# Packed constant loads, an earlier first scan, and a final layernorm apply shared between ScalarE and VectorE

A Trainium2 kernel in raw Bass, reviewed for correctness before it was run.

## The reference

~~~python
import numpy as np
import jax
import jax.numpy as jnp
def _softmax(x, axis=-1):
    return jax.nn.softmax(x, axis=axis)
def _gelu(x):
    return jax.nn.gelu(x, approximate=True)
def _silu(x):
    return jax.nn.silu(x)
def _sigmoid(x):
    return jax.nn.sigmoid(x)
def _layernorm(x, axis=-1, eps=1e-05):
    m = jnp.mean(x, axis=axis, keepdims=True)
    v = jnp.var(x, axis=axis, keepdims=True)
    return (x - m) / jnp.sqrt(v + eps)
def _scatter_add(tgt, idx, src, axis=0):
    return tgt.at[idx].add(src)
def _segment_sum(src, seg, n):
    return jax.ops.segment_sum(src, seg, n)
kernel_name = 'mk_seq_postln_d1_jaxref_r8_ca8631'
def setup_inputs(seed: int=0):
    np.random.seed(seed)
    _w = jnp.asarray
    def _L0_attn_setup():
        import jax, jax.numpy as jnp
        from jax import lax
        import numpy as np
        D = 128
        H = 16
        DK = D // 2 // H
        DV = D // H
        GATE_NORM = 16.0
        SCALE = DK ** (-0.5)
        EPS = 1e-05
        def _split_heads(x, dh):
            B, L, _ = x.shape
            return x.reshape(B, L, H, dh).transpose(0, 2, 1, 3)
        def _gla_scan(q, k, v, log_gate):
            B = q.shape[0]
            qt = jnp.moveaxis(q, 2, 0)
            kt = jnp.moveaxis(k, 2, 0)
            vt = jnp.moveaxis(v, 2, 0)
            gt = jnp.exp(jnp.moveaxis(log_gate, 2, 0))
            def step(state, inp):
                qq, kk, vv, gg = inp
                state = state * gg[..., None] + kk[..., :, None] * vv[..., None, :]
                out = jnp.einsum('bhd,bhde->bhe', qq, state)
                return (state, out)
            init = jnp.zeros((B, H, DK, DV), dtype=q.dtype)
            _, outs = lax.scan(step, init, (qt, kt, vt, gt))
            return jnp.moveaxis(outs, 0, 2)
        key = jax.random.key(seed)
        ks = jax.random.split(key, 10)
        s = 0.02
        return {'inputs': jax.random.normal(ks[0], (4, 512, D), dtype=jnp.float32), 'Wq': jax.random.normal(ks[1], (D, D // 2), dtype=jnp.float32) * s, 'Wk': jax.random.normal(ks[2], (D, D // 2), dtype=jnp.float32) * s, 'Wg1': jax.random.normal(ks[3], (D, 16), dtype=jnp.float32) * s, 'Wg2': jax.random.normal(ks[4], (16, D // 2), dtype=jnp.float32) * s, 'Wv': jax.random.normal(ks[5], (D, D), dtype=jnp.float32) * s, 'Wg': jax.random.normal(ks[6], (D, D), dtype=jnp.float32) * s, 'bg': jax.random.normal(ks[7], (D,), dtype=jnp.float32) * s, 'Wo': jax.random.normal(ks[8], (D, D), dtype=jnp.float32) * s}
    _L0_attn_in = _L0_attn_setup()
    def _L0_ffn_setup():
        import jax, jax.numpy as jnp
        import numpy as np
        K = 2
        key = jax.random.key(seed)
        k1, k2, k3, k4 = jax.random.split(key, 4)
        B, S, D, E, F = (2, 128, 128, 8, 512)
        x = jax.random.normal(k1, (B, S, D), dtype=jnp.float32)
        gate_w = jax.random.normal(k2, (E, D), dtype=jnp.float32) * (1.0 / np.sqrt(D))
        w1 = jax.random.normal(k3, (E, D, F), dtype=jnp.float32) * (1.0 / np.sqrt(D))
        w2 = jax.random.normal(k4, (E, F, D), dtype=jnp.float32) * (1.0 / np.sqrt(F))
        return {'x': x, 'gate_w': gate_w, 'w1': w1, 'w2': w2}
    _L0_ffn_in = _L0_ffn_setup()
    _d = {'L0_attn_inputs': _L0_attn_in['inputs'], 'L0_attn_Wq': _L0_attn_in['Wq'], 'L0_attn_Wk': _L0_attn_in['Wk'], 'L0_attn_Wg1': _L0_attn_in['Wg1'], 'L0_attn_Wg2': _L0_attn_in['Wg2'], 'L0_attn_Wv': _L0_attn_in['Wv'], 'L0_attn_Wg': _L0_attn_in['Wg'], 'L0_attn_bg': _L0_attn_in['bg'], 'L0_attn_Wo': _L0_attn_in['Wo'], 'L0_ffn_gate_w': _L0_ffn_in['gate_w'], 'L0_ffn_w1': _L0_ffn_in['w1'], 'L0_ffn_w2': _L0_ffn_in['w2']}
    _x0 = _d['L0_attn_inputs']
    _d['L0_attn_inputs'] = jax.random.normal(jax.random.fold_in(jax.random.key(seed), 1), (32, 256, 128), dtype=_x0.dtype)
    del _x0
    return _d
def reference(L0_attn_inputs, L0_attn_Wq, L0_attn_Wk, L0_attn_Wg1, L0_attn_Wg2, L0_attn_Wv, L0_attn_Wg, L0_attn_bg, L0_attn_Wo, L0_ffn_gate_w, L0_ffn_w1, L0_ffn_w2):
    def _L0_attn_ref(inputs, Wq, Wk, Wg1, Wg2, Wv, Wg, bg, Wo):
        import jax, jax.numpy as jnp
        from jax import lax
        import numpy as np
        D = 128
        H = 16
        DK = D // 2 // H
        DV = D // H
        GATE_NORM = 16.0
        SCALE = DK ** (-0.5)
        EPS = 1e-05
        def _split_heads(x, dh):
            B, L, _ = x.shape
            return x.reshape(B, L, H, dh).transpose(0, 2, 1, 3)
        def _gla_scan(q, k, v, log_gate):
            B = q.shape[0]
            qt = jnp.moveaxis(q, 2, 0)
            kt = jnp.moveaxis(k, 2, 0)
            vt = jnp.moveaxis(v, 2, 0)
            gt = jnp.exp(jnp.moveaxis(log_gate, 2, 0))
            def step(state, inp):
                qq, kk, vv, gg = inp
                state = state * gg[..., None] + kk[..., :, None] * vv[..., None, :]
                out = jnp.einsum('bhd,bhde->bhe', qq, state)
                return (state, out)
            init = jnp.zeros((B, H, DK, DV), dtype=q.dtype)
            _, outs = lax.scan(step, init, (qt, kt, vt, gt))
            return jnp.moveaxis(outs, 0, 2)
        B, L, _ = inputs.shape
        q = _split_heads(inputs @ Wq, DK)
        k = _split_heads(inputs @ Wk * SCALE, DK)
        kg = _split_heads(inputs @ Wg1 @ Wg2, DK)
        v = _split_heads(inputs @ Wv, DV)
        gate = jax.nn.silu(inputs @ Wg + bg)
        log_gate = jax.nn.log_sigmoid(kg) / GATE_NORM
        o = _gla_scan(q, k, v, log_gate)
        mu = jnp.mean(o, axis=-1, keepdims=True)
        var = jnp.var(o, axis=-1, keepdims=True)
        o = (o - mu) * lax.rsqrt(var + EPS)
        o = o.transpose(0, 2, 1, 3).reshape(B, L, D)
        return gate * o @ Wo
    def _L0_ffn_ref(x, gate_w, w1, w2):
        import jax, jax.numpy as jnp
        import numpy as np
        K = 2
        D = x.shape[-1]
        xt = x.reshape(-1, D)
        T = xt.shape[0]
        E = gate_w.shape[0]
        logits = jnp.einsum('td,ed->te', xt, gate_w)
        w_topk, sel = jax.lax.top_k(logits, K)
        w_topk = jax.nn.softmax(w_topk.astype(jnp.float32), axis=-1).astype(x.dtype)
        combine = jnp.zeros((T, E), dtype=x.dtype)
        combine = combine.at[jnp.arange(T)[:, None], sel].add(w_topk)
        h = jax.nn.silu(jnp.einsum('td,edf->tef', xt, w1))
        y = jnp.einsum('tef,efd->ted', h, w2)
        out = jnp.einsum('ted,te->td', y, combine)
        return out.reshape(x.shape)
    x = L0_attn_inputs
    x = _layernorm(x + _L0_attn_ref(x, L0_attn_Wq, L0_attn_Wk, L0_attn_Wg1, L0_attn_Wg2, L0_attn_Wv, L0_attn_Wg, L0_attn_bg, L0_attn_Wo), axis=-1)
    x = _layernorm(x + _L0_ffn_ref(x, L0_ffn_gate_w, L0_ffn_w1, L0_ffn_w2), axis=-1)
    return x
_drawn_inputs = setup_inputs
def setup_inputs(seed=0):
    import zlib
    import numpy as np
    out = dict(_drawn_inputs(seed))
    spreads = {}
    factors = {'L0_attn_Wg1': 34.134, 'L0_attn_Wg2': 31.43, 'L0_attn_bg': 4.259}
    for name, (base, spread) in spreads.items():
        noise = np.random.default_rng([zlib.crc32(name.encode()), seed]).standard_normal(out[name].shape)
        drawn = base * np.exp(spread * noise) if base else spread * noise
        out[name] = jnp.asarray(drawn.astype(out[name].dtype))
    for name, factor in factors.items():
        out[name] = (out[name] * factor).astype(out[name].dtype)
    return out
~~~

## The kernel before

This version passed the check below.

Parts that the change does not touch are left out, as marked.

~~~python
from contextlib import ExitStack
import concourse.bass as bass
import numpy as np
from concourse import mybir
F32 = mybir.dt.float32
F32R = mybir.dt.float32r
BF16 = mybir.dt.bfloat16
I32 = mybir.dt.int32
U32 = mybir.dt.uint32
ALU = mybir.AluOpType
ACT = mybir.ActivationFunctionType
AX = mybir.AxisListType
P = 128
D = 128
H, DK, DV = 16, 4, 8
HK = H * DK
NB, L = 32, 256
TOKENS = NB * L
E, F = 8, 512
FT = F // P
EPS = 1e-5
GATE_NORM = 16.0
UNIT = 512
TL = UNIT // P
UNITS = TOKENS // UNIT
G = 4
TS = 256
ST = TS // P
TILES = (2 * TOKENS - E) // TS + E
REGION = TOKENS + TS
RB = 4
DUMP = E * REGION
ROW = D + 4
F_DEST, F_EXPERT, F_DW, F_W1 = D, D + 1, D + 2, D + 3
NOWHERE = 1.0e6
CG = 4
TT = TOKENS // P
GROUPS = TT // CG
RC = 4
# ... lines 40 to 59 left out
def wait(eng, sem, value):
    if isinstance(value, int) and value <= 0:
        return
    eng.wait_ge(sem, value)
def steps(eng, first, loop_from, loop_to, last, m, body):
    loop_to -= (loop_to - loop_from) % m
    for s in range(first, loop_from):
        body(Step(s // m, s % m, m), s)
    with eng.Fori(loop_from // m, loop_to // m) as i:
        for c in range(m):
            body(Step(i, c, m), None)
    for s in range(loop_to, last + 1):
        body(Step(s // m, s % m, m), s)
def has(s, k, count):
    return s is None or 0 <= s - k < count
def build(nc, x, Wk, Wq, Wg1, Wg2, WvG, Wg, bg, Wo, gate_wT, w1, w2, ident, center, tri, iota8, out):
    with ExitStack() as ctx:
        def sb(name, shape, dt=F32):
            return ctx.enter_context(nc.sbuf_tensor(name, shape, dt))
        def sb_twice(name, rounded, shape):
            with nc.sbuf_tensor(name, shape, F32) as first:
                pass
            return first, sb(rounded, shape, F32R)
        def sem(name):
            return ctx.enter_context(nc.semaphore(name))
        rows = nc.dram_tensor("expert_rows", (DUMP + TS, ROW), F32).ap()
        ybuf = nc.dram_tensor("expert_out", (2 * TOKENS, D), F32).ap()
        ps = ctx.enter_context(nc.psum_tensor("ps", [P, 8, 512], F32))
        kbank, dbank, zbank, qbank = (ps[:, b, :] for b in range(4))
        vbank = (kbank, dbank, qbank, kbank)
        tbank, obank, wbank = ps[:, 4, :], ps[:, 5, :], ps[:, 6, :]
        lbank = ps[:, 7, 0:TL * E]
        pbank = ps[:, 7, 64:64 + TL * E]
        idn = sb("idn", [P, P])
        cen = sb("cen", [P, G, P])
        tri_f = sb("tri_f", [P, 2, P])
        tri_b = sb("tri_b", [P, 2, P], BF16)
        iota_e = sb("iota_e", [P, 4, E])
        WK, WD, WQ, WG, WV = range(5)
        wx = sb("wx", [P, WV + G, P])
        wxp = sb("wxp", [P, 2, WV + G, P], F32R)
        wg1 = sb("wg1", [P, 16])
        wg1t = sb("wg1t", [16, P])
        wg2 = sb("wg2", [16, HK])
        wv = sb("wv", [P, G, 2, H])
        bgc = sb("bgc", [P, 1])
        nbg = sb("nbg", [P, 1])
        eps = sb("eps", [P, 2])
        wo = sb("wo", [P, D])
        gw = sb("gw", [P, E])
        w1s, w1lo = sb_twice("w1s", "w1lo", [P, E, F])
        w1hi = sb("w1hi", [P, E, F], F32R)
        w2s = sb("w2s", [P, E, FT, D])
        xs = sb("xs", [P, 2, TL, D])
        xr = sb("xr", [P, 2, TL, D])
        xt = sb("xt", [P, 2, 2, UNIT], F32R)
# ... lines 116 to 221 left out
        rows_in = [sem(f"rows_in{k}") for k in range(RB)]
        bx_ps, bx_sb, bw_sb = sem("bx_ps"), sem("bx_sb"), sem("bw_sb")
        h_ps, h_sb, yo_ps, yo_sb = (sem(s) for s in ("h_ps", "h_sb", "yo_ps", "yo_sb"))
        fchain, field_read = sem("fchain"), sem("field_read")
        returned = [sem(f"returned{k}") for k in range(RB)]
        y_in = [sem(f"y_in{k}") for k in range(RC)]
        ya_sb, yr_sb, cchain, cln_sb, crs_sb, csh_sb, co_sb = (
            sem(s) for s in ("ya_sb", "yr_sb", "cchain", "cln_sb", "crs_sb", "csh_sb", "co_sb"))
        stored = sem("stored")
        CONSTS = [(wg1[:], Wg1), (wg2[:], Wg2), (wv[:], WvG), (wx[:, WK, 0:HK], Wk), (wx[:, WK, HK:], Wk),
                  (wx[:, WQ, 0:HK], Wq), (wx[:, WQ, HK:], Wq), (wx[:, WG, :], Wg), (bgc[:], bg)]
        MORE = [(idn[:], ident), (tri_f[:], tri), (cen[:], center), (iota_e[:], iota8), (wo[:], Wo),
                (gw[:], gate_wT)]
        SA = (0, 4, UNITS - 2, UNITS + 1, 2)
        SB = (0, 4, TILES - 1, TILES + 1, RB)
        SC = (0, 4, GROUPS, GROUPS - 1, RC)
        block = ctx.enter_context(nc.Block())
        def settle(eng):
            eng.sem_inc(pool_passed if eng is nc.gpsimd else dve_passed, 1)
        @block.sync
        def _(sp):
# ... lines 243 to 255 left out
            for dst, src in CONSTS:
                sp.dma_start(dst, src).then_inc(const_in, 16)
            load_x(Step(0, 1), 1)
            load_xr(Step(0, 0), 0)
            load_xr(Step(0, 1), 1)
            sp.dma_start(w1s[:], w1.rearrange("e d f -> d e f")).then_inc(expert_in, 16)
            for e in range(E):
                sp.dma_start(w2s[:, e], w2[e].rearrange("(t p) d -> p t d", p=P)).then_inc(expert_in, 16)
            sp.wait_ge(setup_pool, 4)
            sp.dma_start(rows[DUMP:DUMP + TS, :].rearrange("(t p) d -> p t d", p=P), padrow[:]).then_inc(dump_in, 16)
# ... lines 266 to 299 left out
        def _(pool):
# ... lines 301 to 307 left out
            def products(s, k):
# ... lines 309 to 311 left out
                for g in range(G):
                    pool.wait_ge(scan_sb, s.n * G + g + 1)
                    nc.gpsimd.tensor_tensor(state[:, s.par, g], qs[:, s.par], state[:, s.par, g],
                                            ALU.mult).then_inc(qst_sb, 1)
            def split_rest(s, k):
                if has(k, 0, UNITS):
                    pool.wait_ge(w1hi_sb, s.n + 1)
                    nc.gpsimd.tensor_tensor(pieces(w1lo[:])[:, bass.ds(s.n, 1), :],
                                            pieces(w1s[:])[:, bass.ds(s.n, 1), :],
                                            pieces(w1hi[:])[:, bass.ds(s.n, 1), :].bitcast(F32), ALU.subtract).then_inc(w1lo_sb, 1)
            def scatter(s, k):
                if not has(k, 0, UNITS):
# ... lines 324 to 353 left out
            def add_up(s, k):
                if not has(k, 0, GROUPS):
                    return
                pool.wait_ge(y_in[s.of(RC)], (s.turns(RC) + 1) * 32)
                nc.gpsimd.tensor_tensor(y0[:, s.of(RC)], y0[:, s.of(RC)], y1[:, s.of(RC)], ALU.add
                                        ).then_inc(ya_sb, 1)
            steps(pool, *SC, add_up)
        @block.scalar
        def _(act):
            for dst, src in MORE:
                act.dma_start(dst, src).then_inc(const_in, 16)
            nc.scalar.preload_act_table_set("natural_log_exp_and_others")
            act.wait_ge(const_in, 16 * (len(CONSTS) + len(MORE)))
            nc.scalar.activation(nbg[:], bgc[:], ACT.Copy, scale=-1.0).then_inc(nbg_sb, 1)
            act.wait_ge(nbg_sb, 1)
            act.wait_ge(setup_dve, 12 + G)
            def copy_xt(s, k):
                if has(k, 0, UNITS):
                    act.wait_ge(xt_ps, s.n + 1)
                    wait(act, v_ps, (s.n - 1) * G)
                    nc.scalar.activation(xt[:, s.par, 0], tbank, ACT.Copy).then_inc(xt_sb, 1)
            def softplus_in(s, k):
                if not has(k, 0, UNITS):
                    return
                act.wait_ge(d_ps, s.n + 1)
                wait(act, dec_sb, s.n)
                nc.scalar.activation(soft[:, 0], dbank, ACT.Abs).then_inc(abs_sb, 1)
                act.wait_ge(z_ps, s.n + 1)
                wait(act, gsig_sb, s.n)
                nc.scalar.activation(soft[:, 1], zbank, ACT.Abs, bias=bgc[:]).then_inc(abs_sb, 1)
            def softplus(s, k):
                if not has(k, 0, UNITS):
                    return
                act.wait_ge(abs_sb, s.n * 2 + 2)
                nc.scalar.activation(soft[:], soft[:], ACT.Exp, scale=-1.0).then_inc(sexp_sb, 1)
                act.wait_ge(sexp_sb, s.n + 1)
                nc.scalar.activation(soft[:], soft[:], ACT.Ln, bias=1.0).then_inc(sln_sb, 1)
            def copy_k(s, k):
                if has(k, 0, UNITS):
                    act.wait_ge(k_ps, s.n + 1)
                    wait(act, kv_sb, (s.n - 1) * G)
                    nc.scalar.activation(ks[:, s.par], kbank, ACT.Copy, scale=DK ** -0.5).then_inc(k_sb, 1)
            def decay_exp(s, k):
                if not has(k, 0, UNITS):
# ... lines 398 to 400 left out
                nc.scalar.activation(dec[:, s.par].rearrange("p (b l) -> p b l", l=L)[:, :, 1:],
                                     soft[:, 0].rearrange("p (b l) -> p b l", l=L)[:, :, 1:],
                                     ACT.Exp, scale=1.0 / GATE_NORM).then_inc(dec_sb, 1)
            def gate_exp(s, k):
                if has(k, 0, UNITS):
                    act.wait_ge(lsz_sb, s.n + 1)
                    wait(act, gate_sb, s.n)
                    nc.scalar.activation(gsig[:], soft[:, 1], ACT.Exp, bias=bgc[:]).then_inc(gsig_sb, 1)
            def copy_q(s, k):
                if has(k, 0, UNITS):
                    act.wait_ge(q_ps, s.n + 1)
                    wait(act, qst_sb, (s.n - 1) * G)
                    nc.scalar.activation(qs[:, s.par], qbank, ACT.Copy).then_inc(q_sb, 1)
            def square(s, k):
                if has(k, 0, UNITS):
                    act.wait_ge(o_ps, s.n + 1)
                    wait(act, on_sb, s.n)
                    nc.scalar.activation(osq[:], obank, ACT.Square).then_inc(osq_sb, 1)
            def root(src, tmp, dst, bias, tmp_sb, dst_sb, n):
                nc.scalar.activation(tmp, src, ACT.Ln, bias=bias).then_inc(tmp_sb, 1)
                act.wait_ge(tmp_sb, n + 1)
                nc.scalar.activation(dst, tmp, ACT.Exp, scale=-0.5).then_inc(dst_sb, 1)
            def head_root(s, k):
                if has(k, 0, UNITS):
# ... lines 425 to 432 left out
            def layer_apply(s, k):
# ... lines 434 to 440 left out
                for t in range(TL):
                    nc.scalar.activation(ys[:, s.par, t, 0:D], wbank[:, t * D:(t + 1) * D], ACT.Identity,
                                         bias=lsh[:, t:t + 1], scale=lrs[:, t:t + 1]).then_inc(y_sb, 1)
            def split_lead(s, k):
                if has(k, 0, UNITS):
                    act.wait_ge(expert_in, 16 * (1 + E))
                    nc.scalar.activation(pieces(w1hi[:])[:, bass.ds(s.n, 1), :], pieces(w1s[:])[:, bass.ds(s.n, 1), :],
                                         ACT.Copy).then_inc(w1hi_sb, 1)
            def copy_yt(s, k):
                if has(k, 0, UNITS):
                    act.wait_ge(y_t, s.n + 1)
                    wait(act, lg_ps, s.n)
                    nc.scalar.activation(yt[:], tbank, ACT.Copy).then_inc(yt_sb, 1)
            def keep_y(s, k):
                if has(k, 0, UNITS):
                    act.wait_ge(y_sb, (s.n + 1) * TL)
                    nc.scalar.activation(yres[:, bass.ds(s.n * TL, TL), :], ys[:, s.par, :, 0:D],
                                         ACT.Copy).then_inc(yres_sb, 1)
            def weight_exp(s, k):
                if has(k, 0, UNITS):
# ... lines 461 to 463 left out
            def row_fields(s, k):
# ... lines 465 to 469 left out
                nc.scalar.activation(ys[:, s.par, :, F_DEST], dest[:, bass.ds(s.n * TL, TL)], ACT.Copy
                                     ).then_inc(dest_sb, 1)
                nc.scalar.activation(ys[:, s.par, :, F_EXPERT], idf[:, :, 0], ACT.Copy).then_inc(ef_sb, 1)
            for stage in (copy_xt, copy_k, softplus_in, copy_q, softplus):
                stage(Step(0, 0), 0)
# ... lines 475 to 503 left out
            def weigh(s, k):
# ... lines 505 to 510 left out
                for t in range(ST):
                    nc.scalar.activation(yo[:, s.of(RB), t, :], ps[:, 5 + s.par, t * D:(t + 1) * D], ACT.Copy,
                                         scale=fw[:, s.of(RB), t:t + 1]).then_inc(yo_sb, 1)
            def bodyb(s, k):
                weigh(s - 2, None if k is None else k - 2)
                silu(s, k)
            steps(act, *SB, bodyb)
            ov = out.rearrange("(t p) d -> p t d", p=P)
            nc.scalar.preload_act_table_set("natural_log_exp_and_others")
            def final_root(s, k):
                if has(k, 0, GROUPS):
                    act.wait_ge(cchain, (s.n + 1) * (2 * CG))
                    wait(act, co_sb, (s.n - 1) * CG)
                    wait(act, crs_sb, s.n)
                    root(cmv[:, s.par, :, 1], cln[:], crs[:, s.par], eps[:, 0:1], cln_sb, crs_sb, s.n)
            def final_apply(s, k):
                if has(k, 0, GROUPS):
                    act.wait_ge(csh_sb, s.n + 1)
                    for t in range(CG):
                        row = yres[:, bass.ds(s.n * CG + t, 1), :].rearrange("p a d -> p (a d)")
                        nc.scalar.activation(row, row, ACT.Identity, bias=csh[:, s.par, t:t + 1],
                                             scale=crs[:, s.par, t:t + 1]).then_inc(co_sb, 1)
            def store(s, k):
                if has(k, 0, GROUPS):
                    act.wait_ge(co_sb, (s.n + 1) * CG)
                    act.dma_start(ov[:, bass.ds(s.n * CG, CG), :], yres[:, bass.ds(s.n * CG, CG), :]
                                  ).then_inc(stored, 16)
            def bodyc(s, k):
                k1, k2 = (None, None) if k is None else (k - 1, k - 2)
                final_root(s, k)
                final_apply(s - 1, k1)
                store(s - 1, k1)
            steps(act, 0, 4, GROUPS, GROUPS, RC, bodyc)
            act.wait_ge(stored, GROUPS * 16)
        @block.tensor
        def _(pe):
            pe.wait_ge(const_in, 16 * (len(CONSTS) + len(MORE)))
            def turn(bank, src, tiles, done):
                for t in range(tiles):
                    mm = nc.tensor.transpose(bank[:, t * P:(t + 1) * P], src(t), idn[:])
                mm.then_inc(done, 1)
            def turn_x(s, k):
                if has(k, 0, UNITS):
                    pe.wait_ge(x_in[s.par], (s.half + 1) * 16)
                    wait(pe, yt_sb, s.n - 2)
                    turn(tbank, lambda t: xs[:, s.par, t, :], TL, xt_ps)
            PARTS = ((0, 0), (1, 0), (0, 1))
            def project(s, bank, w, done):
                for m, (a, b) in enumerate(PARTS):
                    if done is k_ps and m == 2:
                        pe.wait_ge(xrest_sb, s.n + 1)
                    mm = nc.tensor.matmul(bank, wxp[:, a, w, :], xt[:, s.par, b], start=(m == 0), stop=(m == 2))
                mm.then_inc(done, 1)
            def keys(s, k):
                if has(k, 0, UNITS):
# ... lines 566 to 576 left out
            def gate_inputs(s, k):
                if has(k, 0, UNITS):
                    wait(pe, gate_sb, s.n)
                    project(s, zbank, WG, z_ps)
            def values(s, k, g):
                if has(k, 0, UNITS):
                    free = (k_sb, lsd_sb, q_sb, kv_sb)[g]
                    pe.wait_ge(free, s.n * G + 1 if g == 3 else s.n + 1)
                    project(s, vbank[g], WV + g, v_ps)
            def heads(s, k):
# ... lines 587 to 590 left out
                for t in range(TL):
                    for g in range(G):
                        mm = nc.tensor.matmul(obank[:, t * P:(t + 1) * P], state[:, s.par, g, t * P:(t + 1) * P],
                                              cen[:, g, :], start=(g == 0), stop=(g == G - 1))
                mm.then_inc(o_ps, 1)
            def turn_o(s, k):
                if has(k, 0, UNITS):
                    pe.wait_ge(on_sb, s.n + 1)
                    wait(pe, yt_sb, s.n)
                    wait(pe, xrest_sb, s.n + 3 if k is None else min(s.n + 3, UNITS))
                    turn(tbank, lambda t: on[:, s.par, t * P:(t + 1) * P], TL, on_t)
            def residual(s, k):
                if has(k, 0, UNITS):
                    pe.wait_ge(xr_in[s.par], (s.half + 1) * 16)
                    wait(pe, y_sb, s.n * TL)
                    nc.tensor.matmul(wbank, idn[:], xr[:, s.par].rearrange("p t d -> p (t d)"),
                                     start=True, stop=False)
            def project_o(s, k):
                if not has(k, 0, UNITS):
                    return
                pe.wait_ge(go_sb, s.n + 1)
                for t in range(TL):
                    mm = nc.tensor.matmul(wbank[:, t * P:(t + 1) * P], go[:, t * P:(t + 1) * P], wo[:],
                                          start=False, stop=(t == TL - 1))
                mm.then_inc(wo_ps, 1)
            def turn_y(s, k):
                if has(k, 0, UNITS):
                    pe.wait_ge(y_sb, (s.n + 1) * TL)
                    pe.wait_ge(go_sb, s.n + 1)
                    turn(tbank, lambda t: ys[:, s.par, t, 0:D], TL, y_t)
            def logits(s, k):
                if not has(k, 0, UNITS):
                    return
                pe.wait_ge(yt_sb, s.n + 1)
                wait(pe, schain, s.n * 3)
                for t in range(TL):
                    mm = nc.tensor.matmul(lbank[:, t * E:(t + 1) * E], yt[:, t * P:(t + 1) * P], gw[:],
                                          start=True, stop=True)
                mm.then_inc(lg_ps, 1)
            def positions(s, k):
                if not has(k, 0, UNITS):
                    return
                pe.wait_ge(mask_sb, s.n + 1)
# ... lines 634 to 637 left out
                    nc.tensor.matmul(pbank[:, t * E:], tri_b[:, 1, :], m[:, 0:(TL - t) * E],
                                     start=False, stop=False)
                for t in range(TL):
                    mm = nc.tensor.matmul(pbank[:, t * E:(t + 1) * E], tri_b[:, 1, :], carry[:],
                                          start=False, stop=(t == TL - 1))
                mm.then_inc(pos_ps, 1)
            nc.tensor.transpose(tbank[0:16, 0:P], wg1[:], idn[:]).then_inc(wg1t_ps, 1)
            pe.wait_ge(setup_dve, 1)
            nc.tensor.matmul(obank[:, 0:HK], wg1t[:], wg2[:], start=True, stop=True).then_inc(wdec_ps, 1)
            turn_x(Step(0, 0), 0)
            pe.wait_ge(setup_dve, 12 + G)
            for stage in (keys, decays, gate_inputs, queries):
                stage(Step(0, 0), 0)
# ... lines 651 to 670 left out
            pe.wait_ge(carry_sb, UNITS + 1)
            nc.tensor.matmul(obank[:, 0:E], tri_b[:, 1, :], carry[:], start=True, stop=True).then_inc(cnt_ps, 1)
            def turn_rows(s, k):
                if has(k, 0, TILES):
# ... lines 675 to 677 left out
            def hidden(s, k):
# ... lines 679 to 683 left out
                for f in range(FT):
# ... lines 685 to 688 left out
                    if f % 2:
                        mm.then_inc(h_ps, 1)
            def outputs(s, k):
                if not has(k, 0, TILES):
# ... lines 693 to 696 left out
                for t in range(ST):
                    for f in range(FT):
                        mm = nc.tensor.matmul(
                            ps[:, 5 + s.par, t * P:(t + 1) * P], hb[:, s.par, f, t * P:(t + 1) * P],
                            w2s[:, bass.ds(e, 1), f, :].rearrange("p a d -> p (a d)"),
                            start=(f == 0), stop=(f == FT - 1))
                mm.then_inc(yo_ps, 1)
            pe.wait_ge(table_sb, 2)
            turn_rows(Step(0, 0, RB), 0)
# ... lines 706 to 708 left out
                hidden(s, k)
                outputs(s - 1, k1)
            steps(pe, *SB, bodyb)
        @block.vector
        def _(dve):
            v = nc.vector
            dve.wait_ge(const_in, 16 * (len(CONSTS) + len(MORE)))
            dve.wait_ge(nbg_sb, 1)
            dve.wait_ge(wg1t_ps, 1)
            v.tensor_copy(wg1t[:], tbank[0:16, 0:P]).then_inc(setup_dve, 1)
            v.tensor_copy(tri_b[:], tri_f[:]).then_inc(setup_dve, 1)
            v.memset(carry[:], 0.0).then_inc(carry_sb, 1)
            for g in range(G):
                v.tensor_copy(wx[:, WV + g, :].rearrange("p (a k) -> p a k", k=DK),
                              wv[:, g].rearrange("p j h -> p (j h)").unsqueeze(2).to_broadcast([P, 2 * H, DK])
                              ).then_inc(setup_dve, 1)
            dve.wait_ge(wdec_ps, 1)
            for j in range(2):
                v.tensor_copy(wx[:, WD, j * HK:(j + 1) * HK], obank[:, 0:HK]).then_inc(setup_dve, 1)
            dve.wait_ge(setup_dve, 4 + G)
            v.tensor_copy(wxp[:, 0], wx[:]).then_inc(setup_dve, 1)
            dve.wait_ge(setup_dve, 5 + G)
            v.tensor_tensor(wxp[:, 1], wx[:], wxp[:, 0].bitcast(F32), ALU.subtract).then_inc(setup_dve, 1)
            dve.wait_ge(setup_pool, 7)
            v.tensor_copy(iop[:], iop_i[:]).then_inc(setup_dve, 1)
            v.tensor_copy(iot[:], iot_i[:]).then_inc(setup_dve, 1)
            v.tensor_copy(dest[:], dest_i[:]).then_inc(setup_dve, 1)
            v.memset(dec[:].rearrange("p u (b l) -> p u b l", l=L)[:, :, :, 0:1], 0.0).then_inc(setup_dve, 1)
            v.memset(eps[:, 0:1], EPS).then_inc(setup_dve, 1)
            v.memset(eps[:, 1:2], DV * EPS).then_inc(setup_dve, 1)
            def log_sigmoid_d(s, k):
                if has(k, 0, UNITS):
                    dve.wait_ge(sln_sb, s.n + 1)
                    v.scalar_tensor_tensor(out=soft[:, 0], in0=dbank, scalar=0.0, in1=soft[:, 0], op0=ALU.min,
                                           op1=ALU.subtract).then_inc(lsd_sb, 1)
            def log_sigmoid_z(s, k):
                if has(k, 0, UNITS):
                    v.scalar_tensor_tensor(out=soft[:, 1], in0=zbank, scalar=nbg[:], in1=soft[:, 1], op0=ALU.min,
                                           op1=ALU.subtract).then_inc(lsz_sb, 1)
            def split_x(s, k):
                if has(k, 0, UNITS):
# ... lines 750 to 752 left out
            def keys_values(s, k, g):
                if has(k, 0, UNITS):
# ... lines 755 to 757 left out
                    wait(dve, scan_sb, (s.n - 1) * G + g + 1)
                    v.tensor_tensor(kv[:, g], vbank[g], ks[:, s.par], ALU.mult).then_inc(kv_sb, 1)
            def scan(s, k, g):
                if has(k, 0, UNITS):
                    dve.wait_ge(kv_sb, s.n * G + g + 1)
                    dve.wait_ge(dec_sb, s.n + 1)
                    wait(dve, o_ps, s.n - 1)
                    v.tensor_tensor_scan(state[:, s.par, g], dec[:, s.par], kv[:, g], 0.0,
                                         ALU.mult, ALU.add).then_inc(scan_sb, 1)
            def gates(s, k):
                if not has(k, 0, UNITS):
                    return
                dve.wait_ge(gsig_sb, s.n + 1)
                v.scalar_tensor_tensor(out=gate[:, s.par], in0=zbank, scalar=bgc[:], in1=gsig[:], op0=ALU.add,
                                       op1=ALU.mult).then_inc(gate_sb, 1)
            def head_sum(s, k):
                if has(k, 0, UNITS):
                    dve.wait_ge(osq_sb, s.n + 1)
                    wait(dve, hln_sb, s.n)
                    v.tensor_reduce(hss[:], osq[:].rearrange("p (h e) -> p h e", e=DV), AX.X, ALU.add
                                    ).then_inc(hss_sb, 1)
            def head_apply(s, k):
                if has(k, 0, UNITS):
                    dve.wait_ge(hrs_sb, s.n + 1)
                    wait(dve, on_t, s.n - 1)
                    v.scalar_tensor_tensor(out=on[:, s.par].rearrange("p (h e) -> p h e", e=DV),
                                           in0=obank.rearrange("p (h e) -> p h e", e=DV), scalar=DV ** 0.5,
                                           in1=hrs[:].unsqueeze(2).to_broadcast([P, TL * H, DV]),
                                           op0=ALU.mult, op1=ALU.mult).then_inc(on_sb, 1)
            def apply_gate(s, k):
                if has(k, 0, UNITS):
                    dve.wait_ge(on_t, s.n + 1)
                    dve.wait_ge(gate_sb, s.n + 1)
                    wait(dve, wo_ps, s.n)
                    v.tensor_tensor(go[:], tbank, gate[:, s.par], ALU.mult).then_inc(go_sb, 1)
            def layer_stats(s, k):
                if not has(k, 0, UNITS):
                    return
                dve.wait_ge(wo_ps, s.n + 1)
                for t in range(TL):
                    v.bn_stats(st6[:, t, :], wbank[:, t * D:(t + 1) * D]).then_inc(lchain, 1)
                dve.wait_ge(lchain, s.n * 8 + TL)
                settle(dve)
                for t in range(TL):
                    v.bn_aggr(mv[:, t, :], st6[:, t, :]).then_inc(lchain, 1)
            def layer_shift(s, k):
                if has(k, 0, UNITS):
                    dve.wait_ge(lrs_sb, s.n + 1)
                    wait(dve, y_sb, s.n * TL)
                    v.scalar_tensor_tensor(out=lsh[:], in0=mv[:, :, 0], scalar=-1.0, in1=lrs[:],
                                           op0=ALU.mult, op1=ALU.mult).then_inc(lsh_sb, 1)
            def top_logits(s, k):
                if not has(k, 0, UNITS):
# ... lines 811 to 813 left out
                for t in range(TL):
                    v.max(m8[:, t, :], lbank[:, t * E:(t + 1) * E]).then_inc(rchain, 1)
            def top_experts(s, k):
                if not has(k, 0, UNITS):
# ... lines 818 to 838 left out
            def masks(s, k):
# ... lines 840 to 842 left out
                wait(dve, pos_ps, s.n)
                v.tensor_tensor(mask[:], oneh[:, :, 0, :], oneh[:, :, 1, :], ALU.add).then_inc(mask_sb, 1)
            def mask_sums(s, k):
                if not has(k, 0, UNITS):
                    return
                dve.wait_ge(mask_sb, s.n + 1)
                v.tensor_reduce(msum[:], mask[:].rearrange("p t e -> p e t"), AX.X, ALU.add).then_inc(rchain, 1)
            def weights_slots(s, k):
                if not has(k, 0, UNITS):
                    return
                dve.wait_ge(we_sb, s.n + 1)
                v.tensor_scalar(we1[:], we[:], 1.0, None, ALU.add).then_inc(wchain, 1)
                dve.wait_ge(pos_ps, s.n + 1)
                v.tensor_tensor(sbase[:], pbank.rearrange("p (t e) -> p t e", e=E),
                                iota_e[:, 1:2, :].to_broadcast([P, TL, E]), ALU.add).then_inc(schain, 1)
                dve.wait_ge(wchain, s.n * 3 + 1)
                v.reciprocal(w0[:], we1[:]).then_inc(wchain, 1)
# ... lines 860 to 863 left out
                dve.wait_ge(wchain, s.n * 3 + 2)
                v.tensor_tensor(w1f[:], w0[:], we[:], ALU.mult).then_inc(wchain, 1)
                dve.wait_ge(rchain, (s.n + 1) * 11)
                v.tensor_tensor(carry[:], carry[:], msum[:], ALU.add).then_inc(carry_sb, 1)
                dve.wait_ge(schain, s.n * 3 + 2)
                v.tensor_reduce(slotf[:], sprod[:].rearrange("p t c e -> p (t c) e"), AX.X, ALU.add
# ... lines 870 to 873 left out
                v.tensor_copy(ys[:, s.par, :, F_W1], w1f[:]).then_inc(field_sb, 1)
                v.tensor_tensor(ys[:, s.par, :, F_DW], w0[:], w1f[:], ALU.subtract).then_inc(field_sb, 1)
                dve.wait_ge(schain, s.n * 3 + 3)
                v.tensor_copy(slot[:, s.par], slotf[:]).then_inc(slot_sb, 1)
            split_x(Step(0, 0), 0)
            def body(s, k):
                k1, k2, kn = (None,) * 3 if k is None else (k - 1, k - 2, k + 1)
                log_sigmoid_d(s, k)
                layer_shift(s - 2, k2)
                keys_values(s, k, 0)
                log_sigmoid_z(s, k)
                keys_values(s, k, 1)
                scan(s, k, 0)
                head_sum(s - 1, k1)
                keys_values(s, k, 2)
                scan(s, k, 1)
                keys_values(s, k, 3)
                split_x(s + 1, kn)
                top_logits(s - 2, k2)
# ... lines 893 to 914 left out
            dve.wait_ge(cnt_ps, 1)
            v.tensor_tensor(padi[:], obank[:, 0:E], iota_e[:, 1, :], ALU.add).then_inc(pad_sb, 1)
            link(v.tensor_scalar(cnti[:], obank[:, 0:E], float(TS - 1), None, ALU.add))
            link(v.tensor_scalar(cnts[:], cnti[:], TS.bit_length() - 1, None, ALU.arith_shift_right))
# ... lines 919 to 923 left out
            link(v.tensor_tensor(tgs[:], tge[:], over_t(tstep[:]), ALU.mult))
            v.tensor_reduce(texp[:], tge[:], AX.X, ALU.add).then_inc(tchain, 1)
            n[0] += 1
            link(v.tensor_reduce(trow[:], tgs[:], AX.X, ALU.add))
# ... lines 928 to 951 left out
            def fields(s, k):
# ... lines 953 to 958 left out
                dve.wait_ge(fchain, s.n * 3 + 1)
                v.tensor_tensor(fwd[:], fsel[:], xl[:, s.of(RB), :, F_DW], ALU.mult).then_inc(fchain, 1)
                dve.wait_ge(fchain, s.n * 3 + 2)
                wait(dve, yo_sb, (s.n - RB + 1) * ST)
                wait(dve, returned[s.of(RB)], s.turns(RB) * (ST * 16))
                v.tensor_tensor(fw[:, s.of(RB)], fwd[:], xl[:, s.of(RB), :, F_W1], ALU.add).then_inc(fchain, 1)
                v.scalar_tensor_tensor(out=fdst[:, s.of(RB)], in0=fsel[:], scalar=-float(TOKENS),
                                       in1=xl[:, s.of(RB), :, F_DEST], op0=ALU.mult, op1=ALU.add
# ... lines 967 to 975 left out
            def final_add(s, k):
                if has(k, 0, GROUPS):
                    dve.wait_ge(ya_sb, s.n + 1)
                    group = yres[:, bass.ds(s.n * CG, CG), :]
                    v.tensor_tensor(group, group, y0[:, s.of(RC)], ALU.add).then_inc(yr_sb, 1)
            def final_stats(s, k):
                if not has(k, 0, GROUPS):
                    return
                dve.wait_ge(yr_sb, s.n + 1)
                wait(dve, cchain, s.n * (2 * CG))
                settle(dve)
                for t in range(CG):
                    v.bn_stats(cs6[:, t, :], yres[:, bass.ds(s.n * CG + t, 1), :].rearrange("p a d -> p (a d)")
                               ).then_inc(cchain, 1)
            def final_aggr(s, k):
                if not has(k, 0, GROUPS):
                    return
                dve.wait_ge(cchain, s.n * (2 * CG) + CG)
                wait(dve, crs_sb, s.n - 1)
                wait(dve, csh_sb, s.n - 1)
                settle(dve)
                for t in range(CG):
                    v.bn_aggr(cmv[:, s.par, t, :], cs6[:, t, :]).then_inc(cchain, 1)
            def final_shift(s, k):
                if not has(k, 0, GROUPS):
                    return
                dve.wait_ge(crs_sb, s.n + 1)
                wait(dve, co_sb, (s.n - 1) * CG)
                v.scalar_tensor_tensor(out=csh[:, s.par], in0=cmv[:, s.par, :, 0], scalar=-1.0, in1=crs[:, s.par],
                                       op0=ALU.mult, op1=ALU.mult).then_inc(csh_sb, 1)
            def bodyc(s, k):
                k1, k2 = (None, None) if k is None else (k - 1, k - 2)
                final_add(s, k)
                final_stats(s - 1, k1)
                final_shift(s - 2, k2)
                final_aggr(s - 1, k1)
            steps(dve, 0, 4, GROUPS, GROUPS + 1, RC, bodyc)
_OUT = (TOKENS, D)
def kernel(L0_attn_inputs, L0_attn_Wq, L0_attn_Wk, L0_attn_Wg1, L0_attn_Wg2, L0_attn_Wv, L0_attn_Wg, L0_attn_bg,
           L0_attn_Wo, L0_ffn_gate_w, L0_ffn_w1, L0_ffn_w2):
    import concourse.bacc as _bacc
    from concourse.bass_utils import run_bass_kernel_spmd as _run
    f32 = np.float32
    arrays = {
        "x": np.ascontiguousarray(np.asarray(L0_attn_inputs).reshape(UNITS, TL, P, D).transpose(0, 2, 1, 3)),
        "Wk": np.ascontiguousarray(L0_attn_Wk),
        "Wq": np.ascontiguousarray(L0_attn_Wq),
        "Wg1": np.ascontiguousarray(L0_attn_Wg1),
        "Wg2": np.ascontiguousarray(L0_attn_Wg2),
        "WvG": np.ascontiguousarray(np.asarray(L0_attn_Wv).reshape(D, H, G, 2).transpose(0, 2, 3, 1)),
        "Wg": np.ascontiguousarray(L0_attn_Wg),
        "bg": np.ascontiguousarray(np.asarray(L0_attn_bg).reshape(D, 1)),
        "Wo": np.ascontiguousarray(L0_attn_Wo),
        "gate_wT": np.ascontiguousarray(np.asarray(L0_ffn_gate_w).T),
        "w1": np.ascontiguousarray(L0_ffn_w1),
        "w2": np.ascontiguousarray(L0_ffn_w2),
    }
    head_of_row = np.tile(np.repeat(np.arange(H), DK), 2)
    j_of_row = np.repeat(np.arange(2), HK)
    head_of_col, dv_of_col = np.repeat(np.arange(H), DV), np.tile(np.arange(DV), H)
    same_head = head_of_row[:, None, None] == head_of_col[None, None, :]
    same_dv = (2 * np.arange(G)[None, :, None] + j_of_row[:, None, None]) == dv_of_col[None, None, :]
    arrays["center"] = (same_head * (same_dv - 1.0 / DV)).astype(f32)
    arrays["ident"] = np.eye(P, dtype=f32)
    arrays["tri"] = np.stack([np.triu(np.ones((P, P), f32), 1), np.ones((P, P), f32)], 1)
    steps_ = np.where(np.arange(E) < E - 1, REGION, 2 * DUMP)
    arrays["iota8"] = np.broadcast_to(np.stack([np.arange(E), np.arange(E) * REGION, np.ones(E), steps_]
                                               ).astype(f32), (P, 4, E)).copy()
    nc = _bacc.Bacc("TRN2", target_bir_lowering=False, num_devices=1)
    aps = {n: nc.dram_tensor(n, a.shape, mybir.dt.from_np(a.dtype), kind="ExternalInput").ap()
           for n, a in arrays.items()}
    out = nc.dram_tensor("out", _OUT, F32, kind="ExternalOutput").ap()
    build(nc, out=out, **aps)
    r = _run(nc, [arrays], core_ids=[0])
    return r.results[0]["out"].reshape(np.asarray(L0_attn_inputs).shape)
~~~

## The change

The fifteen small constant loads are replaced by four DMAs. The host lays constants side by side in `setup`, `others` and `projections`, and the kernel takes column views of the two packed tiles, with the weight slots reordered so that one transfer fills three of them. In the attention loop the first scan moves ahead of the second key-value product. In the last phase one row of every four is normalised by VectorE as (x - mean) * rstd, which relieves ScalarE.

~~~diff
--- before.py
+++ after.py
@@ -71,9 +71,11 @@
     for s in range(loop_to, last + 1):
         body(Step(s // m, s % m, m), s)
 def has(s, k, count):
     return s is None or 0 <= s - k < count
-def build(nc, x, Wk, Wq, Wg1, Wg2, WvG, Wg, bg, Wo, gate_wT, w1, w2, ident, center, tri, iota8, out):
+SETUP = {"ident": P, "Wg1": 16, "Wv": D, "bg": 1}
+OTHERS = {"center": G * P, "tri": 2 * P, "numbers": 4 * E, "Wo": D, "gate_w": E}
+def build(nc, x, projections, setup, others, Wg2, w1, w2, out):
     with ExitStack() as ctx:
         def sb(name, shape, dt=F32):
             return ctx.enter_context(nc.sbuf_tensor(name, shape, dt))
         def sb_twice(name, rounded, shape):
@@ -89,25 +91,27 @@
         vbank = (kbank, dbank, qbank, kbank)
         tbank, obank, wbank = ps[:, 4, :], ps[:, 5, :], ps[:, 6, :]
         lbank = ps[:, 7, 0:TL * E]
         pbank = ps[:, 7, 64:64 + TL * E]
-        idn = sb("idn", [P, P])
-        cen = sb("cen", [P, G, P])
-        tri_f = sb("tri_f", [P, 2, P])
+        def columns(name, widths):
+            whole, parts, at = sb(name, [P, sum(widths.values())]), [], 0
+            for width in widths.values():
+                parts.append(whole[:, at:at + width])
+                at += width
+            return whole, parts
+        setup_c, (idn, wg1, wv_c, bgc) = columns("setup_c", SETUP)
+        others_c, (cen, tri_f, iota_e, wo, gw) = columns("others_c", OTHERS)
+        wv = wv_c.rearrange("p (g j h) -> p g j h", g=G, j=2)
+        cen = cen.rearrange("p (g d) -> p g d", g=G)
+        iota_e = iota_e.rearrange("p (n e) -> p n e", e=E)
         tri_b = sb("tri_b", [P, 2, P], BF16)
-        iota_e = sb("iota_e", [P, 4, E])
-        WK, WD, WQ, WG, WV = range(5)
+        WK, WQ, WG, WD, WV = range(5)
         wx = sb("wx", [P, WV + G, P])
         wxp = sb("wxp", [P, 2, WV + G, P], F32R)
-        wg1 = sb("wg1", [P, 16])
         wg1t = sb("wg1t", [16, P])
         wg2 = sb("wg2", [16, HK])
-        wv = sb("wv", [P, G, 2, H])
-        bgc = sb("bgc", [P, 1])
         nbg = sb("nbg", [P, 1])
         eps = sb("eps", [P, 2])
-        wo = sb("wo", [P, D])
-        gw = sb("gw", [P, E])
         w1s, w1lo = sb_twice("w1s", "w1lo", [P, E, F])
         w1hi = sb("w1hi", [P, E, F], F32R)
         w2s = sb("w2s", [P, E, FT, D])
         xs = sb("xs", [P, 2, TL, D])
@@ -224,15 +228,12 @@
         h_ps, h_sb, yo_ps, yo_sb = (sem(s) for s in ("h_ps", "h_sb", "yo_ps", "yo_sb"))
         fchain, field_read = sem("fchain"), sem("field_read")
         returned = [sem(f"returned{k}") for k in range(RB)]
         y_in = [sem(f"y_in{k}") for k in range(RC)]
-        ya_sb, yr_sb, cchain, cln_sb, crs_sb, csh_sb, co_sb = (
-            sem(s) for s in ("ya_sb", "yr_sb", "cchain", "cln_sb", "crs_sb", "csh_sb", "co_sb"))
+        ya_sb, yr_sb, cchain, cln_sb, crs_sb, csh_sb, co_sb, cl_sb = (
+            sem(s) for s in ("ya_sb", "yr_sb", "cchain", "cln_sb", "crs_sb", "csh_sb", "co_sb", "cl_sb"))
         stored = sem("stored")
-        CONSTS = [(wg1[:], Wg1), (wg2[:], Wg2), (wv[:], WvG), (wx[:, WK, 0:HK], Wk), (wx[:, WK, HK:], Wk),
-                  (wx[:, WQ, 0:HK], Wq), (wx[:, WQ, HK:], Wq), (wx[:, WG, :], Wg), (bgc[:], bg)]
-        MORE = [(idn[:], ident), (tri_f[:], tri), (cen[:], center), (iota_e[:], iota8), (wo[:], Wo),
-                (gw[:], gate_wT)]
+        CONSTS = [(setup_c[:], setup), (wg2[:], Wg2), (wx[:, WK:WG + 1, :], projections), (others_c[:], others)]
         SA = (0, 4, UNITS - 2, UNITS + 1, 2)
         SB = (0, 4, TILES - 1, TILES + 1, RB)
         SC = (0, 4, GROUPS, GROUPS - 1, RC)
         block = ctx.enter_context(nc.Block())
@@ -359,13 +360,11 @@
                                         ).then_inc(ya_sb, 1)
             steps(pool, *SC, add_up)
         @block.scalar
         def _(act):
-            for dst, src in MORE:
-                act.dma_start(dst, src).then_inc(const_in, 16)
             nc.scalar.preload_act_table_set("natural_log_exp_and_others")
-            act.wait_ge(const_in, 16 * (len(CONSTS) + len(MORE)))
-            nc.scalar.activation(nbg[:], bgc[:], ACT.Copy, scale=-1.0).then_inc(nbg_sb, 1)
+            act.wait_ge(const_in, 16 * len(CONSTS))
+            nc.scalar.activation(nbg[:], bgc, ACT.Copy, scale=-1.0).then_inc(nbg_sb, 1)
             act.wait_ge(nbg_sb, 1)
             act.wait_ge(setup_dve, 12 + G)
             def copy_xt(s, k):
                 if has(k, 0, UNITS):
@@ -379,9 +378,9 @@
                 wait(act, dec_sb, s.n)
                 nc.scalar.activation(soft[:, 0], dbank, ACT.Abs).then_inc(abs_sb, 1)
                 act.wait_ge(z_ps, s.n + 1)
                 wait(act, gsig_sb, s.n)
-                nc.scalar.activation(soft[:, 1], zbank, ACT.Abs, bias=bgc[:]).then_inc(abs_sb, 1)
+                nc.scalar.activation(soft[:, 1], zbank, ACT.Abs, bias=bgc).then_inc(abs_sb, 1)
             def softplus(s, k):
                 if not has(k, 0, UNITS):
                     return
                 act.wait_ge(abs_sb, s.n * 2 + 2)
@@ -404,9 +403,9 @@
             def gate_exp(s, k):
                 if has(k, 0, UNITS):
                     act.wait_ge(lsz_sb, s.n + 1)
                     wait(act, gate_sb, s.n)
-                    nc.scalar.activation(gsig[:], soft[:, 1], ACT.Exp, bias=bgc[:]).then_inc(gsig_sb, 1)
+                    nc.scalar.activation(gsig[:], soft[:, 1], ACT.Exp, bias=bgc).then_inc(gsig_sb, 1)
             def copy_q(s, k):
                 if has(k, 0, UNITS):
                     act.wait_ge(q_ps, s.n + 1)
                     wait(act, qst_sb, (s.n - 1) * G)
@@ -519,21 +518,22 @@
             nc.scalar.preload_act_table_set("natural_log_exp_and_others")
             def final_root(s, k):
                 if has(k, 0, GROUPS):
                     act.wait_ge(cchain, (s.n + 1) * (2 * CG))
-                    wait(act, co_sb, (s.n - 1) * CG)
+                    wait(act, co_sb, (s.n - 1) * (CG - 1))
                     wait(act, crs_sb, s.n)
                     root(cmv[:, s.par, :, 1], cln[:], crs[:, s.par], eps[:, 0:1], cln_sb, crs_sb, s.n)
             def final_apply(s, k):
                 if has(k, 0, GROUPS):
                     act.wait_ge(csh_sb, s.n + 1)
-                    for t in range(CG):
+                    for t in range(CG - 1):
                         row = yres[:, bass.ds(s.n * CG + t, 1), :].rearrange("p a d -> p (a d)")
                         nc.scalar.activation(row, row, ACT.Identity, bias=csh[:, s.par, t:t + 1],
                                              scale=crs[:, s.par, t:t + 1]).then_inc(co_sb, 1)
             def store(s, k):
                 if has(k, 0, GROUPS):
-                    act.wait_ge(co_sb, (s.n + 1) * CG)
+                    act.wait_ge(co_sb, (s.n + 1) * (CG - 1))
+                    act.wait_ge(cl_sb, s.n + 1)
                     act.dma_start(ov[:, bass.ds(s.n * CG, CG), :], yres[:, bass.ds(s.n * CG, CG), :]
                                   ).then_inc(stored, 16)
             def bodyc(s, k):
                 k1, k2 = (None, None) if k is None else (k - 1, k - 2)
@@ -543,12 +543,12 @@
             steps(act, 0, 4, GROUPS, GROUPS, RC, bodyc)
             act.wait_ge(stored, GROUPS * 16)
         @block.tensor
         def _(pe):
-            pe.wait_ge(const_in, 16 * (len(CONSTS) + len(MORE)))
+            pe.wait_ge(const_in, 16 * len(CONSTS))
             def turn(bank, src, tiles, done):
                 for t in range(tiles):
-                    mm = nc.tensor.transpose(bank[:, t * P:(t + 1) * P], src(t), idn[:])
+                    mm = nc.tensor.transpose(bank[:, t * P:(t + 1) * P], src(t), idn)
                 mm.then_inc(done, 1)
             def turn_x(s, k):
                 if has(k, 0, UNITS):
                     pe.wait_ge(x_in[s.par], (s.half + 1) * 16)
@@ -602,16 +602,16 @@
             def residual(s, k):
                 if has(k, 0, UNITS):
                     pe.wait_ge(xr_in[s.par], (s.half + 1) * 16)
                     wait(pe, y_sb, s.n * TL)
-                    nc.tensor.matmul(wbank, idn[:], xr[:, s.par].rearrange("p t d -> p (t d)"),
+                    nc.tensor.matmul(wbank, idn, xr[:, s.par].rearrange("p t d -> p (t d)"),
                                      start=True, stop=False)
             def project_o(s, k):
                 if not has(k, 0, UNITS):
                     return
                 pe.wait_ge(go_sb, s.n + 1)
                 for t in range(TL):
-                    mm = nc.tensor.matmul(wbank[:, t * P:(t + 1) * P], go[:, t * P:(t + 1) * P], wo[:],
+                    mm = nc.tensor.matmul(wbank[:, t * P:(t + 1) * P], go[:, t * P:(t + 1) * P], wo,
                                           start=False, stop=(t == TL - 1))
                 mm.then_inc(wo_ps, 1)
             def turn_y(s, k):
                 if has(k, 0, UNITS):
@@ -623,9 +623,9 @@
                     return
                 pe.wait_ge(yt_sb, s.n + 1)
                 wait(pe, schain, s.n * 3)
                 for t in range(TL):
-                    mm = nc.tensor.matmul(lbank[:, t * E:(t + 1) * E], yt[:, t * P:(t + 1) * P], gw[:],
+                    mm = nc.tensor.matmul(lbank[:, t * E:(t + 1) * E], yt[:, t * P:(t + 1) * P], gw,
                                           start=True, stop=True)
                 mm.then_inc(lg_ps, 1)
             def positions(s, k):
                 if not has(k, 0, UNITS):
@@ -640,9 +640,9 @@
                 for t in range(TL):
                     mm = nc.tensor.matmul(pbank[:, t * E:(t + 1) * E], tri_b[:, 1, :], carry[:],
                                           start=False, stop=(t == TL - 1))
                 mm.then_inc(pos_ps, 1)
-            nc.tensor.transpose(tbank[0:16, 0:P], wg1[:], idn[:]).then_inc(wg1t_ps, 1)
+            nc.tensor.transpose(tbank[0:16, 0:P], wg1, idn).then_inc(wg1t_ps, 1)
             pe.wait_ge(setup_dve, 1)
             nc.tensor.matmul(obank[:, 0:HK], wg1t[:], wg2[:], start=True, stop=True).then_inc(wdec_ps, 1)
             turn_x(Step(0, 0), 0)
             pe.wait_ge(setup_dve, 12 + G)
@@ -711,13 +711,13 @@
             steps(pe, *SB, bodyb)
         @block.vector
         def _(dve):
             v = nc.vector
-            dve.wait_ge(const_in, 16 * (len(CONSTS) + len(MORE)))
+            dve.wait_ge(const_in, 16 * len(CONSTS))
             dve.wait_ge(nbg_sb, 1)
             dve.wait_ge(wg1t_ps, 1)
             v.tensor_copy(wg1t[:], tbank[0:16, 0:P]).then_inc(setup_dve, 1)
-            v.tensor_copy(tri_b[:], tri_f[:]).then_inc(setup_dve, 1)
+            v.tensor_copy(tri_b[:].rearrange("p a q -> p (a q)"), tri_f).then_inc(setup_dve, 1)
             v.memset(carry[:], 0.0).then_inc(carry_sb, 1)
             for g in range(G):
                 v.tensor_copy(wx[:, WV + g, :].rearrange("p (a k) -> p a k", k=DK),
                               wv[:, g].rearrange("p j h -> p (j h)").unsqueeze(2).to_broadcast([P, 2 * H, DK])
@@ -767,9 +767,9 @@
             def gates(s, k):
                 if not has(k, 0, UNITS):
                     return
                 dve.wait_ge(gsig_sb, s.n + 1)
-                v.scalar_tensor_tensor(out=gate[:, s.par], in0=zbank, scalar=bgc[:], in1=gsig[:], op0=ALU.add,
+                v.scalar_tensor_tensor(out=gate[:, s.par], in0=zbank, scalar=bgc, in1=gsig[:], op0=ALU.add,
                                        op1=ALU.mult).then_inc(gate_sb, 1)
             def head_sum(s, k):
                 if has(k, 0, UNITS):
                     dve.wait_ge(osq_sb, s.n + 1)
@@ -881,10 +881,10 @@
                 log_sigmoid_d(s, k)
                 layer_shift(s - 2, k2)
                 keys_values(s, k, 0)
                 log_sigmoid_z(s, k)
+                scan(s, k, 0)
                 keys_values(s, k, 1)
-                scan(s, k, 0)
                 head_sum(s - 1, k1)
                 keys_values(s, k, 2)
                 scan(s, k, 1)
                 keys_values(s, k, 3)
@@ -999,11 +999,14 @@
             def final_shift(s, k):
                 if not has(k, 0, GROUPS):
                     return
                 dve.wait_ge(crs_sb, s.n + 1)
-                wait(dve, co_sb, (s.n - 1) * CG)
+                wait(dve, co_sb, (s.n - 1) * (CG - 1))
                 v.scalar_tensor_tensor(out=csh[:, s.par], in0=cmv[:, s.par, :, 0], scalar=-1.0, in1=crs[:, s.par],
                                        op0=ALU.mult, op1=ALU.mult).then_inc(csh_sb, 1)
+                last = yres[:, bass.ds(s.n * CG + CG - 1, 1), :].rearrange("p a d -> p (a d)")
+                v.tensor_scalar(last, last, cmv[:, s.par, CG - 1, 0:1], crs[:, s.par, CG - 1:CG],
+                                ALU.subtract, ALU.mult).then_inc(cl_sb, 1)
             def bodyc(s, k):
                 k1, k2 = (None, None) if k is None else (k - 1, k - 2)
                 final_add(s, k)
                 final_stats(s - 1, k1)
@@ -1017,31 +1020,31 @@
     from concourse.bass_utils import run_bass_kernel_spmd as _run
     f32 = np.float32
     arrays = {
         "x": np.ascontiguousarray(np.asarray(L0_attn_inputs).reshape(UNITS, TL, P, D).transpose(0, 2, 1, 3)),
-        "Wk": np.ascontiguousarray(L0_attn_Wk),
-        "Wq": np.ascontiguousarray(L0_attn_Wq),
-        "Wg1": np.ascontiguousarray(L0_attn_Wg1),
         "Wg2": np.ascontiguousarray(L0_attn_Wg2),
-        "WvG": np.ascontiguousarray(np.asarray(L0_attn_Wv).reshape(D, H, G, 2).transpose(0, 2, 3, 1)),
-        "Wg": np.ascontiguousarray(L0_attn_Wg),
-        "bg": np.ascontiguousarray(np.asarray(L0_attn_bg).reshape(D, 1)),
-        "Wo": np.ascontiguousarray(L0_attn_Wo),
-        "gate_wT": np.ascontiguousarray(np.asarray(L0_ffn_gate_w).T),
         "w1": np.ascontiguousarray(L0_ffn_w1),
         "w2": np.ascontiguousarray(L0_ffn_w2),
     }
     head_of_row = np.tile(np.repeat(np.arange(H), DK), 2)
     j_of_row = np.repeat(np.arange(2), HK)
     head_of_col, dv_of_col = np.repeat(np.arange(H), DV), np.tile(np.arange(DV), H)
     same_head = head_of_row[:, None, None] == head_of_col[None, None, :]
     same_dv = (2 * np.arange(G)[None, :, None] + j_of_row[:, None, None]) == dv_of_col[None, None, :]
-    arrays["center"] = (same_head * (same_dv - 1.0 / DV)).astype(f32)
-    arrays["ident"] = np.eye(P, dtype=f32)
-    arrays["tri"] = np.stack([np.triu(np.ones((P, P), f32), 1), np.ones((P, P), f32)], 1)
+    center = (same_head * (same_dv - 1.0 / DV)).astype(f32)
+    triangle = np.stack([np.triu(np.ones((P, P), f32), 1), np.ones((P, P), f32)], 1)
     steps_ = np.where(np.arange(E) < E - 1, REGION, 2 * DUMP)
-    arrays["iota8"] = np.broadcast_to(np.stack([np.arange(E), np.arange(E) * REGION, np.ones(E), steps_]
-                                               ).astype(f32), (P, 4, E)).copy()
+    numbers = np.broadcast_to(np.stack([np.arange(E), np.arange(E) * REGION, np.ones(E), steps_]).astype(f32),
+                              (P, 4, E))
+    def beside(widths, *parts):
+        parts = [np.asarray(a).reshape(P, n) for a, n in zip(parts, widths.values(), strict=True)]
+        return np.ascontiguousarray(np.concatenate(parts, 1))
+    Wk, Wq = np.asarray(L0_attn_Wk), np.asarray(L0_attn_Wq)
+    arrays["projections"] = np.ascontiguousarray(np.stack(
+        [np.concatenate([Wk, Wk], 1), np.concatenate([Wq, Wq], 1), np.asarray(L0_attn_Wg)], 1))
+    arrays["setup"] = beside(SETUP, np.eye(P, dtype=f32), L0_attn_Wg1,
+                             np.asarray(L0_attn_Wv).reshape(D, H, G, 2).transpose(0, 2, 3, 1), L0_attn_bg)
+    arrays["others"] = beside(OTHERS, center, triangle, numbers, L0_attn_Wo, np.asarray(L0_ffn_gate_w).T)
     nc = _bacc.Bacc("TRN2", target_bir_lowering=False, num_devices=1)
     aps = {n: nc.dram_tensor(n, a.shape, mybir.dt.from_np(a.dtype), kind="ExternalInput").ap()
            for n, a in arrays.items()}
     out = nc.dram_tensor("out", _OUT, F32, kind="ExternalOutput").ap()
~~~

## The check

The check is the build for the chip, then a run in the instruction-level simulator with its race detector on. The run must end, and the outputs must be finite and agree with the reference within bounds. The ways it can end:

A. it passes
B. a data race: two accesses to the same memory (SBUF, PSUM or DRAM) that nothing orders, a PSUM bank conflict among them
C. a semaphore race: a wait that different increments can meet, or an increment or clear that is not ordered with a wait and can change what the wait sees
D. deadlock or hang: instructions wait on each other for ever, whether the build finds the cycle, the simulator stops, or the run times out
E. NaN or inf turns up in an output or on the way
F. wrong values: finite, but they differ from the reference by more than the check allows
G. a read of memory that was never written or still holds another tile's data, or an access out of bounds
H. the build refuses the kernel: no space, an operand or instruction that the hardware rules do not allow, or a check of the builder such as low-precision accumulation
I. the chip stops the program with an error

## The review, before the run

**Final rows shared by two engines (highest risk).** `final_apply` now covers `range(CG - 1)`, so `co_sb` rises by 3 per group. All three visible waits follow: `(s.n - 1) * (CG - 1)` in `final_root` and `final_shift`, and `(s.n + 1) * (CG - 1)` in `store`. After 16 groups `co_sb` is 48 and `cl_sb` is 16, which are exactly the last store's thresholds.

The VectorE instruction updates row `s.n * CG + CG - 1` in place.
- Its input comes from `final_add(n)`. `final_stats(n)` has already waited for `yr_sb` at n+1.
- Its mean and rstd are covered by `dve.wait_ge(crs_sb, s.n + 1)`. ScalarE reached that value only after `cchain` showed all aggregates of group n, so the `bn_stats` reads of the row are over too.
- ScalarE writes rows 0 to 2 and VectorE writes row 3, so their bytes are disjoint.
- The store DMA waits for both `co_sb` and `cl_sb`.

**Reuse of `crs[:, s.par]`.** `final_root(n)` overwrites what the VectorE row of group n-2 read. ScalarE runs `store(n-2)` in the preceding body, and that store waits for `cl_sb` at n-1. This closes the hazard.

**Reuse of `cmv[:, s.par]` (least trusted).** `final_aggr(n)` overwrites the mean read by the new `tensor_scalar` of group n-2. Its explicit wait `wait(dve, csh_sb, s.n - 1)` names only the instruction before that one, and VectorE never waits on `cl_sb`.

However, `final_aggr(n)` also waits for `cchain` at 8n+4. That value is reached by `final_stats(n)`, which VectorE issues one body later than `final_shift(n-2)`. VectorE is strict FIFO, so completion of those statistics implies that the earlier read is over.

The passing version appears to lean on the same argument. `mask_sums` overwrites `msum` after waiting only for `mask_sb`, while the previous reader of `msum` signals `carry_sb`. A checker that demanded a direct edge here would be a surprise.

**Scan moved up.** `scan(s, k, 0)` needs `kv_sb` at 4n+1, which `keys_values(s, k, 0)` supplies. It also needs `dec_sb` at n+1 and `o_ps` at n-1.

`decay_exp(n)` depends on `log_sigmoid_d(n)`, which opens the body. Only `keys_values(s, k, 1)` is delayed. The visible consumer `values(..., 3)` waits for 4n+1, not 4n+2. A cycle would require ScalarE to reach `decay_exp(n)` only after unit n+1's projections. The single `soft` buffer and `wait(act, dec_sb, s.n)` in `softplus_in` rule that out for the next softplus. The omitted engine bodies leave a small residue of doubt.

**Constant semaphore.** Four DMAs add 64 to `const_in`, and the ScalarE, TensorE and VectorE waits are all `16 * len(CONSTS)`. Each wait is for the full total, so no partial count can satisfy it.

**Layouts.**
- `SETUP` totals 128+16+128+1 = 273 columns and `OTHERS` totals 512+256+32+128+8 = 936. Host order matches dictionary order, and `strict=True` checks the counts.
- `Wv` flattens as (g, j, h), matching the view. `center` flattens as (g, d) and `numbers` as (n, e).
- `triangle` is 256 flat columns, and `tri_b` is flattened to match.
- `projections` is [128, 3, 128] in the order K, Q, G, matching slots 0 to 2. VectorE writes WD = 3 and WV = 4 to 7 before the whole-`wx` copy, so nothing is read unwritten.
- `setup_dve` still counts to 12+G.

**Operands and space.** `bgc`, `cmv[..., 0:1]` and `crs[..., CG - 1:CG]` are fp32 [P, 1] scalars. All offsets are multiples of 4 bytes. Packing adds no SBUF bytes, and one extra semaphore is minor. The matmul operands stay unit stride in the free dimension.

**Numerics.** (x - mean) * rstd equals the previous affine form up to rounding. `csh` is still computed for the last row but not used there.

Chances: A 83%, B 7%, C 2%, D 3%, E 0.5%, F 2%, G 0.5%, H 2%, I 0%.

Forecast: A.

## The result

The version passed the check.

## Why

The run shows only that the whole version passes. No variant with a part left out is printed, so the slips below are worked out from the code and were not run.

**Counts in the final phase.** `TOKENS` is 8192, so `TT` is 64 and `GROUPS` is 16. ScalarE raises `co_sb` by 3 per group and VectorE raises `cl_sb` by 1, which gives 48 and 16 at the end. The last store waits for exactly these values, through `act.wait_ge(co_sb, (s.n + 1) * (CG - 1))` and `act.wait_ge(cl_sb, s.n + 1)`.

Had `store` kept the factor `CG`, it would have hung at group 0. On ScalarE `final_apply(0)` comes first and `store(0)` second. `store(0)` would wait for 4 with the semaphore at 3, and the next increments lie behind it in the same queue.

**The `cl_sb` wait does two jobs.** It orders VectorE's write of the fourth row before the store DMA. It also protects `crs[:, s.par]`: `store(n-2)` stands in body n-1 of ScalarE, and `final_root(n)`, which overwrites that half, stands in body n. Without the wait the row write and the store of the last group would be unordered. The `crs` reuse would then rest on VectorE's order alone: `final_root(n)` waits for `cchain` at 8n+8, which `final_aggr(n)` reaches behind the read in VectorE's queue.

**`cmv[:, s.par]`.** On VectorE the order is as follows:
- body n holds `final_shift(n-2)`, whose new `tensor_scalar` reads the mean;
- body n+1 holds `final_stats(n)` and then `final_aggr(n)`, which overwrites it.

`dve.wait_ge(cchain, s.n * (2 * CG) + CG)` needs the four `bn_stats` of group n, and these stand behind the read in VectorE's queue. In the printed lines no ScalarE path gives this order without VectorE's own order. `final_shift(n-1)` waits for `final_root(n-1)`, which precedes `store(n-2)` and so does not carry `cl_sb`. The safety therefore rests on VectorE's order plus a `cchain` wait. The detector reported nothing there.

**Fresh values.** The row, its mean and its rstd reach `tensor_scalar` through `dve.wait_ge(crs_sb, s.n + 1)`. ScalarE gives that only after `act.wait_ge(cchain, (s.n + 1) * (2 * CG))`.

**The moved scan.** In both versions `scan(s, k, 0)` stands before `keys_values` 2 and 3. The passing earlier version therefore already rules out that `decay_exp(n)` needs `kv_sb` at 4n+3 or above. Only a need for 4n+2 could be new. The bank that this count frees is `dbank`. `softplus_in(n+1)` reads the next `dbank`, and it stands after `decay_exp(n)` because of `wait(act, dec_sb, s.n)`. The TensorE and ScalarE loop bodies are left out above, so the run closes the rest.

**Constants.** Four DMAs give 64, and each visible wait asks for `16 * len(CONSTS)`. The skill page on DMA says that a partial count does not tell which bytes have landed, so a smaller threshold would not have been safe.

`WK, WQ, WG` are now slots 0 to 2, in the order of the host's `np.stack`. `beside` checks the number of parts and the element counts. It would not catch a swap of `ident` and `Wv`, which are both 128 wide.

**Not settled.** The printed result does not say how far the outputs lie from the reference, nor whether the change saves time.

## On a chip

The `cmv` reuse rests on VectorE finishing its instructions in order; the PSUM skill page calls that queue strict FIFO, but no chip run of this kernel is shown. The gain from fewer loads and from sharing the final rows was not measured in anything shown, and ScalarE's table-based rounding on silicon is likewise open.

## The review in hindsight

The forecast was right. What decided it was refusing to stop at `wait(dve, csh_sb, s.n - 1)`, which covers only the instruction before the new `tensor_scalar`. The review went on to the `cchain` wait and counted bodies, and found that `final_stats(n)` comes one body after the read. It also saw that the store's `cl_sb` wait protects `crs`.

One support was weaker than it read. The `msum` precedent is only partial, because some lines of `masks` are left out and could hold a further wait.

For the moved scan, the review named the one delayed product, hence the one new count 4n+2, checked `values(..., 3)`, argued from `softplus_in` against a cycle and kept a residue of doubt for the omitted bodies. It did not add that the passing earlier version, with `scan(s, k, 0)` already before `keys_values` 2 and 3, rules out a need for the higher counts.

The review also did not mention that `ident` and `Wv` have equal widths, a swap that `strict=True` and the reshape would miss. The host order is correct here, so nothing came of it.

## What to carry to other kernels

When one engine hands part of a loop's work to another, recount every wait on the old semaphore, and list each buffer that the new instruction reads: every later writer of it needs an order after that read. If the direct wait names an earlier instruction, look for a wait on the completion of an instruction issued later by the same in-order compute engine. When loads are merged under one DMA semaphore, every waiter should ask for the new full total, as the DMA skill page says that partial counts prove nothing about which bytes landed.
